# A change to a kernel

A Trainium2 kernel in raw Bass. Each change is traced through the code before it is run; then its result is given, and at the end why.

## The inputs

From the reference program:

~~~python
kernel_name = 'mk_gnn_resnorm_d1_gnn_r8_2c994b'
~~~

The reference program's inputs, by name, type and shape:

~~~text
x: float32 [6250, 64]
src: int32 [206250]
dst: int32 [206250]
edge_attr_64: float32 [206250, 64]
L0_gnn_u: float32 [1, 16]
L0_gnn_W1a: float32 [128, 128]
L0_gnn_b1a: float32 [128]
L0_gnn_W1b: float32 [64, 128]
L0_gnn_b1b: float32 [64]
L0_gnn_W2a: float32 [128, 128]
L0_gnn_b2a: float32 [128]
L0_gnn_W2b: float32 [64, 128]
L0_gnn_b2b: float32 [64]
L0_gnn_Wr: float32 [64, 128]
L0_gnn_br: float32 [64]
~~~

## The kernel

This version passes the check below. Parts that the changes do not touch are left out, as marked.

~~~python
import numpy as np
import concourse.bass as bass
from concourse import mybir
from contextlib import ExitStack
N = 6250
E = 206250
D = 64
H = 128
GE = 512
NQ = 403
NT = 4 * NQ
NBK = 13
BQ = 31
BG = 2 * BQ
NC = 49
CL = NC + 1
R = 3
KC = 120
PART = 65
ROW = R * 3 * PART + 1
RUN = 14
CAP = 128 * RUN
# ... lines 23 to 30 left out
WIN = 64
PB = 13
LEAD = 44
FIRST = -LEAD // 2
# ... lines 35 to 41 stand in the diff
TABLES = BQ * (NBK - 1) - 2
TAILS = TABLES + 4
BIG = 1024.0
MAGIC = 12582912.0
EPS = 1e-5
# ... lines 47 to 53 stand in the diff
HALF = RUN * R // 2
def program(nc, xt, dstr, srcc, dstc, ea, wpk, cst, pos3, out):
    f32, bf16, i32, i16 = mybir.dt.float32, mybir.dt.bfloat16, mybir.dt.int32, mybir.dt.int16
    ALU, ACT, AX = mybir.AluOpType, mybir.ActivationFunctionType, mybir.AxisListType
    region = nc.dram_tensor("region", [ROWS, ROW // 2], i32, kind="Internal").ap()
# ... lines 59 to 62 left out
    with ctx:
        def sb(name, shape, dt=f32):
            return ctx.enter_context(nc.sbuf_tensor(name, shape, dt))
        def pb(name, n):
            return ctx.enter_context(nc.psum_tensor(name, [128, n], f32))
        def sem(name):
            return ctx.enter_context(nc.semaphore(name))
        W = sb("W", [128, W_ALL])
        C = sb("C", [128, C_ALL])
        ident = C[:, C_ID:C_ID + 128]
        pos_of = sb("pos_of", [128, R, 128], i16)
        trib = sb("trib", [128, 128], bf16)
        oneb = sb("oneb", [128, 128], bf16)
# ... lines 76 to 82 stand in the diff
        Wc = sb("Wc", [128, D])
        WRX = sb("WRX", [65, D])
        G = sb("G", [64, D])
        di = sb("di", [128, 4, GE], i32)
        base = sb("base", [128, 4])
        wf = sb("wf", [128, 4])
        wb = sb("wb", [128, 4], i32)
# ... lines 90 to 92 left out
        spi = sb("spi", [1, 4], i32)
        state = sb("state", [1, 8])
        trip = sb("trip", [1, 2], i32)
        baseB = sb("baseB", [128, NQ])
        sc = sb("sc", [128, NT], i32)
# ... lines 98 to 123 stand in the diff
        Dz = sb("Dz", [128, 2, 3, BG])
        S = sb("S", [128, 4, 2, 128], bf16)
        dsum = sb("dsum", [KC, 2, 8])
        dest = sb("dest", [KC, 8 * NDC], i32)
        ntot = sb("ntot", [NC, 1])
# ... lines 129 to 142 left out
        Z = sb("Z", [128, 2, 3, 8, PART])
        Zb = Z[:, :, :, :, :].bitcast(bf16)
        Dzb = Dz[:, :, :, :].bitcast(bf16)
        M = sb("M", [128, 2, 4, R, 128], bf16)
# ... lines 147 to 152 left out
        OH = sb("OH", [128, 2, RUN, R, 128], bf16)
# ... lines 154 to 173 left out
        gw = gbuf[:, :, :].bitcast(i32)
        zero = gw[:, 2, 2048:2048 + ROW // 2]
        HH = pb("HH", 512)
        MS = pb("MS", 512)
        CK = pb("CK", 512)
# ... lines 179 to 185 stand in the diff
            return 128 if b < 3 else NQ - 384
        def quads_of(c):
            return min(CQ, NQ - CQ * c)
        def bank4(n):
            return (PA, PBk)[n // 2 % 2][:, 512 * (n % 2):512 * (n % 2) + 512]
        (p_c, p_w, p_sc, p_f, p_g, p_v, p_k, p_t, p_s, p_P, p_pz, p_pt) = [sem(f"p{i}") for i in range(12)]
        p_xt = [sem(f"p_xt{k}") for k in range(4)]
        p_di = [sem(f"p_di{b}") for b in range(4)]
        def ptiles(n):
            return min(4, NC - 4 * n)
        with nc.Block() as block:
            @block.sync
            def _(e):
                e.dma_start(C[:, :], cst).then_inc(p_c, 16)
# ... lines 200 to 210 left out
            def _(e):
# ... lines 212 to 218 left out
                def fold(k, o, i):
                    e.wait_ge(p_f, k)
                    e.activation(o, i, ACT.Copy).then_inc(p_g, 1)
                fold(1, WRX[0:64, :], HH[0:64, 0:D])
                fold(2, G[:, :], MS[0:64, 0:D])
                for n in range(PB):
                    w = 128 * ptiles(n)
                    e.wait_ge(p_P, n + 1)
                    e.activation(pz(n)[:, 0:w], bank4(n)[:, 0:w], ACT.Copy).then_inc(p_pz, 1)
                fold(4, Wc[:, :], HH[:, 0:D])
                fold(5, WRX[64:65, :], MS[64:65, 0:D])
                e.wait_ge(p_k, 16)
            @block.gpsimd
            def _(e):
                e.memset(Z[:, :, :, :, :], 0.0).then_inc(p_t, 1)
# ... lines 234 to 240 stand in the diff
                e.memset(Dz[:, :, :, :], 0.0)
                e.memset(BS[:, :, :, :, :], 0.0)
                e.memset(ind[:, :], 0.0).then_inc(p_t, 1)
                e.wait_ge(p_t, 2)
                e.memset(ind[:, 62:63], 1.0)
                e.memset(Z[:, :, 1, :, 64:65], 1.0).then_inc(p_t, 1)
            @block.vector
            def _(e):
                turn = [0]
                def then(ins):
                    turn[0] += 1
                    ins.then_inc(p_v, 1)
                    e.wait_ge(p_v, turn[0])
# ... lines 254 to 264 stand in the diff
                for b in range(4):
                    n = rowsof(b)
                    e.wait_ge(p_di[b], 16)
                    e.tensor_reduce(base[0:n, b:b + 1], di[0:n, b, :], AX.X, ALU.min)
                    then(e.tensor_reduce(big[0:n, b:b + 1], di[0:n, b, :], AX.X, ALU.max))
                    e.tensor_tensor(span[0:n, b:b + 1], big[0:n, b:b + 1], base[0:n, b:b + 1], ALU.subtract)
                e.wait_ge(p_w, 16)
                e.tensor_copy(pw[0:64, :, :], W[0:64, None, W_E:W_E + H].to_broadcast([64, 4, H]))
# ... lines 273 to 282 left out
            def _(e):
# ... lines 284 to 287 left out
                e.matmul(HH[:, 0:D], C[0:64, C_ID2:C_ID2 + 2 * D], mid, start=False, stop=True).then_inc(p_f, 1)
                e.matmul(MS[0:64, 0:D], W[0:64, W_RZ:W_RZ + D], mid, start=True, stop=True).then_inc(p_f, 1)
                for n in range(PB):
# ... lines 291 to 294 left out
                    for t in range(ptiles(n)):
                        last = e.matmul(bank4(n)[:, 128 * t:128 * t + 128],
                                        xta[:, 512 * n + 128 * t:512 * n + 128 * t + 128],
                                        W[0:65, W_XA:W_XA + H], start=True, stop=True)
                    last.then_inc(p_P, 1)
                    if n == 8:
                        e.wait_ge(p_s, 1)
                        e.matmul(RK[0:1, 0:128], span[:, 4:5], ident, start=True, stop=True).then_inc(p_f, 1)
# ... lines 303 to 305 left out
                e.matmul(MS[64:65, 0:D], W[0:64, W_BR:W_BR + 1], mid, start=False, stop=True).then_inc(p_f, 1)
        trips = nc.alloc_registers("trips", engines=mybir.ALL_ENGINES)
        nc.regs_mov(trips, 1)
        s_ch = [sem(f"s_ch{i}") for i in range(NB)]
        s_pw = [sem(f"s_pw{i}") for i in range(4)]
        s_sc = [sem(f"s_sc{i}") for i in range(NS)]
        s_gb = [sem(f"s_gb{i}") for i in range(3)]
        s_kw = [sem(f"s_kw{i}") for i in range(4)]
        s_nx = [sem(f"s_nx{i}") for i in range(2)]
# ... lines 315 to 327 stand in the diff
        def block_at(i, lag):
            return (i + lag) // BQ if (i + lag) % BQ == 0 and 0 <= (i + lag) // BQ < NBK else None
        def pe_ranks(i):
# ... lines 331 to 337 stand in the diff
        pe_count = {2 * FIRST - 1: 0}
        for i in range(2 * FIRST, 2 * NP + 4):
            pe_count[i] = pe_count[i - 1] + pe_ranks(i)
        def of_pair(m):
            return min(2, NQ - 2 * m)
# ... lines 343 to 348 left out
        with nc.Fori(0, trips) as _k:
            with nc.Block() as block:
                @block.sync
                def _(e):
# ... lines 353 to 366 left out
                    def load_window(q):
# ... lines 368 to 370 left out
                        e.dma_start(pw[64:128, q % 4, :], ptab[bass.ds(w, WIN), :]).then_inc(s_pw[q % 4], 16)
# ... lines 372 to 404 left out
                def _(e):
# ... lines 406 to 430 left out
                    def permute(q, h, beside=None):
                        P = (PA, PBk)[h]
# ... lines 433 to 437 left out
                        for j in range(R):
                            for t in range(2):
                                last = e.matmul(P[:, 256 * j:256 * j + 3 * PART].rearrange("p (k f) -> p k f", k=3),
# ... lines 441 to 443 left out
                                if (j, t) == (R - 1, 1):
                                    last.then_inc((s_pA, s_pB)[h], 1)
                                if beside is not None and (j, t) in ((0, 1), (2, 0)):
                                    message(beside, 2 * h + j // 2)
                    def rank(i, beside=None):
                        if not pe_ranks(i):
                            for j in range(4 if beside is not None else 0):
                                message(beside, j)
                            return
                        if 0 <= i + 4 < NQ:
# ... lines 454 to 469 stand in the diff
                            e.wait_ge(s_tab, 5)
                        if i == TABLES + 3:
                            e.wait_ge(s_tab, 12)
                        last = None
                        if beside is not None:
                            message(beside, 0)
                        q = i + 42
                        if 0 <= q < NQ:
                            e.wait_ge(s_oc, q // 2 + 1)
                            k = q % BQ
                            last = e.matmul(CK[:, 0:4 * CL], ind[:, 30 - k:158 - k],
                                            OC[:, q % OCN, :, :].rearrange("p t c -> p (t c)"),
                                            start=k == 0, stop=k == BQ - 1)
                        if beside is not None:
# ... lines 484 to 507 stand in the diff
                            e.matmul(RK[:, 0:4 * CL], trib[:, :], OC[:, q % OCN, :, :].rearrange("p t c -> p (t c)"),
                                     start=True, stop=False)
                        if beside is not None:
                            message(beside, 2)
                        if 0 <= q < NQ:
                            last = e.matmul(RK[:, 0:4 * CL], sel[:, k:k + 1].to_broadcast([128, 128]),
                                            BS[:, b % 2, :, :, :].rearrange("p g t c -> p (g t c)"),
# ... lines 515 to 518 left out
                        if 0 <= q < NQ:
                            b = q // BQ
                            e.wait_ge(s_S, q // 2 + 1)
                            for g in range(2):
                                k = 2 * (q % BQ) + g
                                at_g = Q_DEST + 3 * ((2 * q + g) % 8)
                                last = e.matmul(RK[:, at_g:at_g + 3], S[:, q % 4, g, :],
                                                Dzb[:, b % 2, :, 2 * k + 1], start=True, stop=True)
                        if i == TABLES + 1:
                            e.wait_ge(s_tab, 2)
# ... lines 529 to 535 stand in the diff
                            last = e.matmul(RK[:, Q_MORE:Q_MORE + 1], C[0:1, C_ONES:C_ONES + 128], state[0:1, 2:3],
                                            start=True, stop=True)
                        last.then_inc(s_rk, 1)
# ... lines 539 to 557 left out
                    def gather_sum(c):
# ... lines 559 to 562 left out
                        for k in range(RUN):
                            if k % TR == 0:
                                e.wait_ge(s_OHv, 2 * c + k // TR + 1)
                            for j in range(R):
                                last = e.matmul(o, OH[:, c % 2, k, j, :],
                                                gb[:, c % 3, ROW * k + 3 * PART * j:ROW * k + 3 * PART * (j + 1)],
                                                start=k == 0 and j == 0, stop=k == RUN - 1 and j == R - 1)
                        last.then_inc(s_acc, 1)
                    def turn(n):
# ... lines 572 to 574 left out
                        for k in range(in_batch(n)):
                            last = e.transpose(PBk[0:64, 512 * (n % 2) + 128 * k:512 * (n % 2) + 128 * k + 128],
                                               NTb[:, n % 2, k, :], ident)
                        last.then_inc(s_tx, 1)
                    def first(n):
# ... lines 580 to 586 left out
                    def second(n):
# ... lines 588 to 591 left out
                        for k in range(in_batch(n)):
# ... lines 593 to 595 left out
                            last = e.matmul(o, xo[:, n % 2, p], WRX[:, :], start=False, stop=True)
                        last.then_inc(s_y, 1)
# ... lines 598 to 600 left out
                    e.wait_ge(s_r, NP)
                    e.wait_ge(s_tail, 2 * NDC)
# ... lines 603 to 611 left out
                    for n in range((NC - 1 - 6) // 4, NBAT):
                        if n > (NC - 1 - 6) // 4:
                            turn(n)
                        if n > (NC - 1 - 7) // 4:
                            first(n)
# ... lines 617 to 619 left out
                def _(e):
                    def relu(q):
                        e.wait_ge(s_h, q + 1)
# ... lines 623 to 638 stand in the diff
                        if g >= NS:
                            e.wait_ge(s_sc[g % NS], 16 * (g // NS))
                        if g == 0:
                            for b in range(4):
                                e.wait_ge(s_kw[b], 16)
                        P = (PA, PBk)[h]
                        e.activation(stb[:, g % NS, 0:9 * PART].rearrange("p (j f) -> p j f", j=R),
                                     P[0:KC, 0:768].rearrange("p (j f) -> p j f", j=R)[:, :, 0:3 * PART],
                                     ACT.Copy).then_inc((s_eA, s_eB)[h], 1)
# ... lines 648 to 658 stand in the diff
                        if 0 <= m < NP:
                            copy_x(m)
                    def copy_zt(n):
# ... lines 662 to 665 left out
                        e.activation(ZT[0:64, n % 2, 0:w], PBk[0:64, 512 * (n % 2):512 * (n % 2) + w],
                                     ACT.Copy).then_inc(s_zt, 1)
# ... lines 668 to 686 left out
                    def ids(c):
# ... lines 688 to 692 left out
                        e.activation(ids2[:, c % 2, :, :].rearrange("p (k j) u -> p k j u", j=R),
                                     of.to_broadcast([128, RUN, R, 2]), ACT.Copy).then_inc(s_id, 1)
# ... lines 695 to 702 left out
                def _(e):
                    links = [0]
                    def link(ins):
                        links[0] += 1
                        ins.then_inc(s_ch1, 1)
                    def after_link():
                        e.wait_ge(s_ch1, links[0])
                    def windows(b):
                        n = rowsof(b)
                        e.tensor_scalar(wb[0:n, b:b + 1], base[0:n, b:b + 1], float(NX - WIN), None, ALU.min)
                        e.tensor_scalar(wf[0:n, b:b + 1], base[0:n, b:b + 1], float(NX - WIN), None, ALU.min).then_inc(s_sw, 1)
                        e.tensor_scalar(diag[0:n, b, 0:n], C[0:n, C_ID:C_ID + n], base[0:n, b:b + 1], None,
                                        ALU.mult).then_inc(s_dg, 1)
                    def keys(b):
                        n = rowsof(b)
                        e.wait_ge(s_sw, b + 1)
                        e.tensor_scalar(keyb[0:n, b, :], di[0:n, b, :], wf[0:n, b:b + 1], None, ALU.subtract).then_inc(s_key, 1)
# ... lines 720 to 726 stand in the diff
                                        baseB[:, BQ * b:BQ * b + BQ, None].to_broadcast([128, BQ, 4]),
# ... lines 728 to 745 stand in the diff
                        e.tensor_tensor(OC[:, q % OCN:q % OCN + of_pair(m), :, :].rearrange(
                                            "p q t (c u) -> p (q t) c u", u=2),
                                        clsb[:, :].rearrange("p (c u) -> p c u", u=2)[:, None, :, :].to_broadcast(
                                            [128, n, CL // 2, 2]),
                                        cls[:, k:k + n, None, :].to_broadcast([128, n, CL // 2, 2]),
                                        ALU.is_equal).then_inc(s_oc, 1)
# ... lines 752 to 756 left out
                    def rest(m):
                        n = 4 * of_pair(m)
                        e.wait_ge(s_x, m + 1)
                        e.tensor_tensor(Z[:, m % 2, 1, 0:n, 0:D],
                                        MS[:, 0:n * D].rearrange("p (j f) -> p j f", f=D),
                                        Zb[:, m % 2, 0, 0:n, 1:2 * D:2], ALU.subtract).then_inc(s_r, 1)
                    def low(m):
                        n = 4 * of_pair(m)
                        e.wait_ge(s_r, m + 1)
                        e.tensor_tensor(Zb[:, m % 2, 2, 0:n, 1:2 * D:2], Z[:, m % 2, 1, 0:n, 0:D],
                                        Zb[:, m % 2, 1, 0:n, 1:2 * D:2], ALU.subtract).then_inc(s_l, 1)
                    def places(q, h):
                        if h == 0:
                            e.wait_ge(s_dst, q + 1)
                            if q >= 2:
                                e.wait_ge(s_pB, q - 1)
                        for t in (2 * h, 2 * h + 1):
                            last = e.tensor_scalar(M[:, q % 2, t, :, :], pos_of[:, :, :], pos[:, q % 16, t:t + 1], None,
                                                   ALU.is_equal)
                        if h:
                            last.then_inc(s_M, 1)
# ... lines 778 to 824 stand in the diff
                        link(e.tensor_tensor(Dz[0:CL, b % 2, 1, :], Dz[0:CL, b % 2, 0, :], Dzb[0:CL, b % 2, 0, 1::2],
                                             ALU.subtract))
                        after_link()
                        link(e.tensor_tensor(Dzb[0:CL, b % 2, 2, 1::2], Dz[0:CL, b % 2, 1, :], Dzb[0:CL, b % 2, 1, 1::2],
                                             ALU.subtract))
                    def stair(m):
                        q, n = 2 * m, 2 * of_pair(m)
                        e.wait_ge(s_ch1, LINKS * ((q + of_pair(m) - 1) // BQ) + LINKS)
                        if q >= 4:
                            e.wait_ge(s_rk, pe_count[q - 3 - 4])
                        k = 2 * (q % (2 * BQ))
                        e.tensor_tensor(S[0:CL, q % 4:q % 4 + of_pair(m), :, 0:KC].rearrange(
# ... lines 837 to 840 left out
                                        ALU.is_ge).then_inc(s_S, 1)
                    def destinations(q):
                        c = q // 4
                        n = 2 * min(4, NQ - 4 * c)
                        e.tensor_reduce(dsum[:, c % 2, 0:n], RK[0:KC, Q_DEST:Q_DEST + 3 * n].rearrange("p (g k) -> p g k", k=3),
                                        AX.X, ALU.add).then_inc(s_tail, 1)
                        e.wait_ge(s_tail, 2 * c + 1)
# ... lines 848 to 854 stand in the diff
                    def tables():
                        e.tensor_scalar(vrow[:, :], RK[:, Q_OFF:Q_OFF + NC], col(C_14P), None, ALU.is_gt).then_inc(s_tab, 1)
                        e.tensor_reduce(state[0:1, 1:2], RK[0:1, Q_OFT:Q_OFT + NC], AX.X, ALU.max).then_inc(s_tab, 1)
                        e.tensor_copy(ntwo[:, :], RK[0:TP, Q_MORE + 1:Q_MORE + 2]).then_inc(s_tab, 1)
                        e.wait_ge(s_tab, 5)
                        e.tensor_scalar(over[:, :], ntwo[:, :], float(CAP), float(OVER), ALU.is_ge, ALU.mult)
                        e.tensor_tensor(wrow[:, :], vrow[:, :], C[:, C_ROWX:C_ROWX + NC], ALU.mult).then_inc(s_tab, 1)
                        e.wait_ge(s_tab, 6)
                        e.tensor_scalar(idx2[:, :], wrow[:, :], float(ZROW), None, ALU.add).then_inc(s_tab, 1)
                        e.tensor_scalar(state[0:1, 2:3], state[0:1, 1:2], float(CAP), None, ALU.is_gt).then_inc(s_tab, 1)
                        e.wait_ge(s_tab, 8)
                        e.scalar_tensor_tensor(state[0:1, 3:4], state[0:1, 2:3], -1.0, state[0:1, 0:1], ALU.add,
                                               ALU.add).then_inc(s_tab, 1)
                        e.wait_ge(s_tab, 9)
                        e.tensor_copy(state[0:1, 0:1], state[0:1, 3:4])
                        e.scalar_tensor_tensor(state[0:1, 5:6], state[0:1, 3:4], 0.0, state[0:1, 4:5], ALU.is_gt,
                                               ALU.add).then_inc(s_tab, 1)
                        e.wait_ge(s_tab, 10)
                        e.tensor_copy(state[0:1, 4:5], state[0:1, 5:6])
                        e.tensor_copy(trip[0:1, 0:1], state[0:1, 5:6])
                        e.scalar_tensor_tensor(tidx[:, :], C[0:TP, C_TAIL:C_TAIL + TR], ntwo[:, 0:1],
                                               over[:, 0:1].to_broadcast([TP, TR]), ALU.add, ALU.add).then_inc(s_tab, 1)
                    def next_pass():
                        e.tensor_copy(moreB[:, :], RK[:, Q_MORE:Q_MORE + 1]).then_inc(s_tab, 1)
                        e.wait_ge(s_tab, 12)
                        e.tensor_scalar(step64[:, :], moreB[:, :], -float(WIN), float(WIN), ALU.mult, ALU.add).then_inc(s_tab, 1)
                        e.tensor_scalar(kt1[:, 0:1], qs[:, :], float(CAP), moreB[0:CL, :], ALU.add,
                                        ALU.mult).then_inc(s_tab, 1)
# ... lines 883 to 889 stand in the diff
                        e.wait_ge(s_rk, pe_count[i])
                        if 0 <= i + 5 < NQ:
# ... lines 892 to 899 stand in the diff
                            chain_places(block_at(i, 10))
                        if block_at(i, 7) is not None:
                            chain_steps(block_at(i, 7))
# ... lines 903 to 908 left out
                    for b in range(4):
                        keys(b)
                    e.wait_ge(s_bb, 4)
# ... lines 912 to 924 stand in the diff
                        if 0 <= m + 3 < NP:
                            stair(m + 3)
                        if 0 <= 2 * m - 1 < NQ:
                            places(2 * m - 1, 0)
                            places(2 * m - 1, 1)
# ... lines 930 to 940 stand in the diff
                        e.wait_ge(s_id, c + 1)
                        if c >= 2:
                            e.wait_ge(s_acc, c - 1)
                        for h in range(2):
                            e.tensor_tensor(
                                OH[:, c % 2, TR * h:TR * h + TR, :, :].rearrange("p k j (n u) -> p (k j) n u", u=2),
                                lane2[:, None, :, :].to_broadcast([128, HALF, 64, 2]),
                                ids2[:, c % 2, HALF * h:HALF * h + HALF, None, :].to_broadcast([128, HALF, 64, 2]),
                                ALU.is_equal).then_inc(s_OHv, 1)
                    def add(p):
# ... lines 951 to 954 left out
                        e.tensor_tensor(t[:, :, 0:D], t[:, :, 0:D], a[:, 0:n, 0:D], ALU.add).then_inc(s_ad, 1)
                        e.wait_ge(s_ad, 3 * p + 1)
                        e.tensor_tensor(t, t, a[:, 0:n, PART:2 * PART], ALU.add).then_inc(s_ad, 1)
                        e.wait_ge(s_ad, 3 * p + 2)
                        e.tensor_tensor(t, t, a[:, 0:n, 2 * PART:3 * PART], ALU.add).then_inc(s_ad, 1)
                    def mean(n):
# ... lines 961 to 964 left out
                        e.tensor_tensor(bt[:, 0:k, :], W[:, None, W_BB:W_BB + D].to_broadcast([128, k, D]),
                                        t[:, :, D:D + 1].to_broadcast([128, k, D]), ALU.mult).then_inc(s_sw, 1)
# ... lines 967 to 969 left out
                        e.tensor_tensor(ut[:, 0:k, :], bt[:, 0:k, :], t[:, :, 0:D], ALU.add).then_inc(s_sw, 1)
# ... lines 971 to 973 left out
                        e.tensor_tensor(NTb[:, n % 2, 0:k, :], ut[:, 0:k, :],
                                        cnt[:, n % 2, 3, 0:k, None].to_broadcast([128, k, D]), ALU.mult).then_inc(s_nt, 1)
                    def variance(n):
# ... lines 977 to 980 left out
                        e.tensor_reduce(cnt[:, n % 2, 1, 0:k], sq[:, n % 2, 0:k, :], AX.X, ALU.add).then_inc(s_var, 1)
                    def finish(n):
# ... lines 983 to 988 left out
                        e.tensor_tensor(ob[:, n % 3, 0:k, :], (MS, RK)[n % 2][:, 0:D * k].rearrange("p (k f) -> p k f", f=D),
                                        cnt[:, n % 2, 0, 0:k, None].to_broadcast([128, k, D]), ALU.mult).then_inc(s_fin, 1)
# ... lines 991 to 1008 left out
                def _(e):
                    e.memset(zero, 0).then_inc(s_zz, 1)
                    for g in range(2 * NQ):
                        q, h = g // 2, g % 2
                        e.wait_ge((s_eA, s_eB)[h], q + 1)
                        if h == 0 and q % 4 == 0:
                            e.wait_ge(s_tail, 2 * (q // 4) + 2)
# ... lines 1016 to 1018 left out
                        if h == 1 and 0 <= r < TR:
                            if r == 0:
                                e.wait_ge(s_tab, 11)
# ... lines 1022 to 1040 left out
def constants():
# ... lines 1042 to 1045 left out
    c[0:64, C_ID2:C_ID2 + 64] = c[0:64, C_ID2 + 64:C_ID2 + 128] = np.eye(64)
    c[:, C_CLS:C_CLS + CL] = 128.0 * np.arange(CL)
    c[:, C_IOTA:C_IOTA + KC] = np.arange(KC)
    c[:, C_ROT:C_ROT + BG] = 128.0 * (np.arange(BG) % NROT)
    c[0:CL, C_DIFF:C_DIFF + CL] = np.eye(CL) - np.eye(CL, k=1)
    c[:, C_ROWX:C_ROWX + NC] = (STRIDE // RUN) * np.arange(NC)[None, :] + p[:, None] + MARGIN // RUN - ZROW
    c[:, C_TRI:C_TRI + 128] = np.triu(np.ones((128, 128)), 1) + BIG * np.eye(128)
# ... lines 1053 to 1065 stand in the diff
    c[:, C_EPS] = EPS
    return c
def places():
# ... lines 1069 to 1106 left out
~~~

## The check

Each version is built for the chip and then run in the instruction-level simulator with its race detector on. The run must end, and the outputs must be finite and agree with the reference within bounds. A version can fail by a data race, a semaphore race, a deadlock, NaN or inf, wrong values, a read of memory that it has not written, or a refusal by the build. The simulator fills memory that was never written with NaN and refuses most reads of bytes that still belong to an earlier tile. The race detector takes semaphore waits and drains, with what follows from them, as order. Queue order serves between TensorE's matmuls and transposes, except in the row-tile case below; on another engine it does not order a compute instruction's write after an earlier compute instruction's read, whatever the distance. It also counts as data races, when nothing orders them, two engines on one PSUM bank and 32-partition quadrant, reads included; two matmuls from different row tiles of one tiling mode into one bank and quadrant; and two Pool instructions in which different Q7 cores both read or both write the same 16 partitions, the cores being counted from each operand's start partition. A wait on an engine's compute instruction covers its earlier compute instructions. Most reads of SBUF or PSUM bytes last written under another tensor's name are refused, padding included.

## Change 1, to the kernel above

~~~diff
--- before.py
+++ after.py
@@ -35,7 +35,9 @@
 OCN = 40
 NB = 3
 CQ = 2
-LINKS = 20
+PARTS = 5
+LINKS = 12
+COPIES = 2
 NP = -(-NQ // 2)
 NDC = -(-NQ // 4)
 NS = 8
@@ -47,7 +49,7 @@
 TW = 65
 W_E, W_XA, W_1B, W_2O, W_2B, W_RZ, W_RX, W_B2A, W_B2B, W_BR, W_BB, W_ALL = (
     0, 128, 256, 320, 448, 576, 640, 768, 769, 770, 771, 835)
-C_ID, C_MID, C_ID2, C_CLS, C_IOTA, C_ROT, C_DIFF, C_ROWX, C_TRI, C_TRI50, C_SEL, C_LANE, C_ONES, C_P64, C_KT, C_14P, C_DC, C_MASK, C_TAIL, C_EPS, C_TWO, C_ALL = (
+C_ID, C_MID, C_ID2, C_CLS, C_IOTA, C_ROT, C_DIFF, C_ROWX, C_TRI, C_TRI50, C_SEL, C_LANE, C_ONES, C_P64, C_KT, C_14P, C_DC, C_NEVER, C_TAIL, C_EPS, C_TWO, C_ALL = (
     0, 128, 192, 320, 370, 490, 552, 602, 651, 779, 829, 891, 1019, 1147, 1148, 1149, 1150, 1151, 1152, 1166, 1168, 1266)
 TR = RUN // 2
 TP = 2 * NC
@@ -76,7 +78,8 @@
         tri50 = sb("tri50", [CL, CL], bf16)
         sel = sb("sel", [128, BQ], bf16)
         ind = sb("ind", [128, 192], bf16)
-        idb = sb("idb", [64, BQ], bf16)
+        rotb = sb("rotb", [1, BG], bf16)
+        tri51 = sb("tri51", [CL, CL], bf16)
         clsb = sb("clsb", [128, CL], bf16)
         iotab = sb("iotab", [CL, KC], bf16)
         laneb = sb("laneb", [128, 128], bf16)
@@ -98,26 +101,19 @@
         dc = sb("dc", [128, NT], i32)
         lid = sb("lid", [128, 4 * 4 * BQ])
         cls = sb("cls", [128, 2 * 4 * BQ, 2], bf16)
-        kd = sb("kd", [128, 4 * BQ])
-        off_lo = sb("off_lo", [128, 4 * BQ])
-        off_any = sb("off_any", [128, 4 * BQ])
+        kd = sb("kd", [128, 4 * BQ], i32)
+        off_any = sb("off_any", [128, 4 * BQ], i32)
         hi = sb("hi", [128, 4 * BQ], i32)
         OC = sb("OC", [128, OCN, 4, CL], bf16)
         pos = sb("pos", [128, 16, 4])
         kt1 = sb("kt1", [CL, BG])
-        kt2 = sb("kt2", [CL, BG])
-        kc = sb("kc", [CL, BG])
         kcb = sb("kcb", [CL, BG], bf16)
         oneg = sb("oneg", [CL, BG])
-        run_in = sb("run_in", [CL, BG])
+        run_in = sb("run_in", [CL, 2, BG])
         at = sb("at", [CL, BG])
-        inside = sb("inside", [CL, BG])
-        end = sb("end", [CL, BG])
-        use = sb("use", [CL, BG])
-        dd = sb("dd", [CL, 4, BG])
-        carry = sb("carry", [CL, 2])
+        dd = sb("dd", [CL, 3, BG])
+        carry = sb("carry", [CL, 1])
         qs = sb("qs", [CL, 1])
-        offs = sb("offs", [CL, 2, BG])
         offs2 = sb("offs2", [CL, 2 * BG, 2], bf16)
         cntS = sb("cntS", [64, 4, CL], bf16)
         BS = sb("BS", [128, 2, 2, 2, CL], bf16)
@@ -179,7 +175,7 @@
         PA = pb("PA", 1024)
         PBk = pb("PBk", 1024)
         RK = pb("RK", 512)
-        Q_OFT, Q_OFF, Q_DEST, Q_MORE = 200, 400, 464, 490
+        Q_OFT, Q_OFI, Q_OFF, Q_DEST, Q_MORE = 200, 300, 400, 464, 490
         def col(c, p=128):
             return C[0:p, c:c + 1]
         def rowsof(b):
@@ -234,7 +230,6 @@
                 e.memset(T[:, :, :], 0.0)
                 e.memset(stg[:, :, :], 0.0)
                 e.memset(oneg[:, :], 1.0)
-                e.memset(carry[:, :], 0.0)
                 e.memset(qs[:, :], 0.0)
                 e.memset(state[:, :], 1.0)
                 e.memset(S[:, :, :, :], 0.0)
@@ -254,11 +249,15 @@
                 e.memset(span[:, :], 0.0)
                 then(e.memset(base[:, :], 0.0))
                 e.memset(oneb[:, :], 1.0)
+                e.memset(cntS[32:64, 1::2, :], 0.0)
+                e.memset(cntS[32:64, 0::2, :], 1.0)
                 e.wait_ge(p_c, 16)
                 e.tensor_copy(trib[:, :], C[:, C_TRI:C_TRI + 128])
                 e.tensor_copy(tri50[:, :], C[0:CL, C_TRI50:C_TRI50 + CL])
                 e.tensor_copy(sel[:, :], C[:, C_SEL:C_SEL + BQ])
-                e.tensor_copy(idb[32:32 + BQ, :], C[32:32 + BQ, C_ID + 32:C_ID + 32 + BQ])
+                e.tensor_copy(rotb[:, :], C[0:1, C_ROT:C_ROT + BG])
+                e.tensor_copy(carry[:, :], C[0:CL, C_NEVER:C_NEVER + 1])
+                e.tensor_tensor(tri51[:, :], C[0:CL, C_TRI50:C_TRI50 + CL], C[0:CL, C_ID:C_ID + CL], ALU.add)
                 e.tensor_copy(clsb[:, :], C[:, C_CLS:C_CLS + CL])
                 e.tensor_copy(iotab[:, :], C[0:CL, C_IOTA:C_IOTA + KC])
                 e.tensor_copy(laneb[:, :], C[:, C_LANE:C_LANE + 128])
@@ -315,13 +314,13 @@
         s_ob = [sem(f"s_ob{i}") for i in range(3)]
         s_xo = [sem(f"s_xo{i}") for i in range(2)]
         (s_key, s_dg, s_bb, s_bc, s_zz,
-         s_idx, s_oc, s_rk, s_ch1, s_S, s_dst, s_tab, s_tail,
+         s_idx, s_oc, s_rk, s_ch1, s_cc, s_S, s_dst, s_tab, s_tail,
          s_oh, s_h, s_relu, s_msg, s_x, s_r, s_l, s_M, s_pA, s_pB, s_eA, s_eB,
          s_OHv, s_acc, s_ad, s_nt, s_tx, s_zt, s_z1, s_r1, s_y, s_sq, s_var, s_rt, s_fin, s_sw, s_zr, s_zs, s_id) = [
-            sem(f"s{i}") for i in range(42)]
+            sem(f"s{i}") for i in range(43)]
         again = [*s_ch, *s_pw, *s_sc, *s_gb, *s_kw, *s_nx, *s_ob, *s_xo,
                  s_key, s_dg, s_bb, s_bc, s_zz,
-                 s_idx, s_oc, s_rk, s_ch1, s_S, s_dst, s_tab, s_tail,
+                 s_idx, s_oc, s_rk, s_ch1, s_cc, s_S, s_dst, s_tab, s_tail,
                  s_oh, s_h, s_relu, s_msg, s_x, s_r, s_l, s_M, s_pA, s_pB, s_eA, s_eB,
                  s_OHv, s_acc, s_ad, s_nt, s_tx, s_zt, s_z1, s_r1, s_y, s_sq, s_var, s_rt, s_fin, s_sw, s_zr, s_zs, s_id]
         TURNS = range(FIRST, NP + 2)
@@ -331,7 +330,7 @@
             return (0 <= i + 42 < NQ or 0 <= i + 5 < NQ or 0 <= i + 4 < NQ or block_at(i, 11) is not None
                     or block_at(i, 10) is not None or block_at(i, 7) is not None or i in (TABLES + 1, TABLES + 2))
         def dve_ranks(i):
-            return (0 <= i + 5 < NQ or block_at(i, 12) is not None or block_at(i, 11) is not None
+            return (0 <= i + 5 < NQ or block_at(i, 11) is not None
                     or block_at(i, 10) is not None or block_at(i, 7) is not None
                     or (0 <= i + 4 < NQ and ((i + 4) % 4 == 3 or i + 4 == NQ - 1))
                     or i in (TABLES + 1, TABLES + 2))
@@ -454,16 +453,16 @@
                             e.wait_ge(s_dst, i + 5)
                         b = block_at(i - 1, 12)
                         if b is not None:
-                            e.wait_ge(s_ch1, LINKS * b + 2)
+                            e.wait_ge(s_cc, COPIES * b + 2)
                         b = block_at(i - 1, 11)
                         if b is not None:
-                            e.wait_ge(s_ch1, LINKS * b + 3)
+                            e.wait_ge(s_ch1, LINKS * b + 1)
                         b = block_at(i - 1, 10)
                         if b is not None:
-                            e.wait_ge(s_ch1, LINKS * b + 7)
+                            e.wait_ge(s_ch1, LINKS * b + 6)
                         b = block_at(i - 1, 7)
                         if b is not None:
-                            e.wait_ge(s_ch1, LINKS * b + 18)
+                            e.wait_ge(s_ch1, LINKS * b + 10)
                         if 0 <= i + 3 < NQ and (i + 3) % 4 == 3:
                             e.wait_ge(s_tail, 2 * ((i + 3) // 4) + 1)
                         if i == TABLES + 2:
@@ -484,24 +483,28 @@
                             message(beside, 1)
                         b = block_at(i, 11)
                         if b is not None:
-                            e.wait_ge(s_ch1, LINKS * b + 2)
+                            e.wait_ge(s_cc, COPIES * b + 1)
                             for g in range(2):
                                 for t in range(2):
                                     last = e.matmul(RK[0:CL, Q_OFF + g:Q_OFF + BG:2],
-                                                    cntS[32:32 + BQ, 2 * g + t, :], idb[32:32 + BQ, :],
+                                                    cntS[32:64, 2 * g + t, :], sel[32:64, :],
                                                     start=t == 0, stop=t == 1)
                         b = block_at(i, 10)
                         if b is not None:
-                            e.wait_ge(s_ch1, LINKS * b + 6)
+                            e.wait_ge(s_ch1, LINKS * b + 2)
                             e.matmul(RK[0:CL, Q_OFF:Q_OFF + BG], tri50[:, :], kcb[:, :], start=True, stop=True)
+                            e.matmul(RK[0:CL, Q_OFI:Q_OFI + BG], tri51[:, :], kcb[:, :], start=True, stop=False)
+                            e.matmul(RK[0:CL, Q_OFI:Q_OFI + BG], oneb[0:1, 0:CL], rotb[:, :], start=False, stop=True)
                             for g in range(2):
                                 last = e.matmul(RK[0:BQ, Q_OFT + CL * g:Q_OFT + CL * g + CL],
                                                 kcb[:, g::2], tri50[:, :], start=True, stop=True)
                         b = block_at(i, 7)
                         if b is not None:
-                            e.wait_ge(s_ch1, LINKS * b + 17)
-                            last = e.matmul(RK[0:CL, Q_OFF:Q_OFF + BG], C[0:CL, C_DIFF:C_DIFF + CL], dd[:, 3, :],
-                                            start=True, stop=True)
+                            e.wait_ge(s_ch1, LINKS * b + 9)
+                            e.matmul(RK[0:CL, Q_OFF:Q_OFF + BG], C[0:CL, C_DIFF:C_DIFF + CL], dd[:, 2, :],
+                                     start=True, stop=False)
+                            last = e.matmul(RK[0:CL, Q_OFF:Q_OFF + BG], C[0:1, C_ID:C_ID + CL],
+                                            C[0:1, C_ROT:C_ROT + BG], start=False, stop=True)
                         q = i + 5
                         if 0 <= q < NQ:
                             b, k = q // BQ, q % BQ
@@ -529,7 +532,7 @@
                             e.matmul(RK[:, Q_OFF:Q_OFF + NC], C[0:NC, C_ONES:C_ONES + 128], dgn[:, :], start=True, stop=True)
                             e.matmul(RK[0:TP, Q_MORE + 1:Q_MORE + 2], C[0:NC, C_TWO:C_TWO + TP], ntot[:, :],
                                      start=True, stop=True)
-                            last = e.matmul(RK[0:1, Q_OFT:Q_OFT + NC], carry[0:NC, NBK % 2:NBK % 2 + 1],
+                            last = e.matmul(RK[0:1, Q_OFT:Q_OFT + NC], run_in[0:NC, (NBK - 1) % 2, BG - 1:BG],
                                             C[0:NC, C_ID:C_ID + NC], start=True, stop=True)
                         if i == TABLES + 2:
                             e.wait_ge(s_tab, 8)
@@ -623,16 +626,26 @@
                         if q >= 2:
                             e.wait_ge(s_msg, q // 2)
                         e.activation(hT[:, q % 2, :], HH[:, :], ACT.Relu).then_inc(s_relu, 1)
+                    def copy_id(m):
+                        n = 4 * of_pair(m)
+                        if m >= 2:
+                            e.wait_ge(s_pB, 2 * m - 2)
+                        e.wait_ge(s_idx, PARTS * ((2 * m + of_pair(m) - 1) // BQ) + PARTS)
+                        k = 8 * m % (16 * BQ)
+                        e.activation(Z[:, m % 2, 0, 0:n, D], lid[:, k:k + n], ACT.Copy)
                     def copy_x(m):
                         n = 4 * of_pair(m)
                         e.wait_ge(s_msg, m + 1)
-                        if m >= 2:
-                            e.wait_ge(s_pB, 2 * m - 2)
                         e.activation(Z[:, m % 2, 0, 0:n, 0:D],
-                                     MS[:, 0:n * D].rearrange("p (j f) -> p j f", f=D), ACT.Copy)
-                        e.wait_ge(s_idx, 6 * ((2 * m + of_pair(m) - 1) // BQ) + 6)
-                        k = 8 * m % (16 * BQ)
-                        e.activation(Z[:, m % 2, 0, 0:n, D], lid[:, k:k + n], ACT.Copy).then_inc(s_x, 1)
+                                     MS[:, 0:n * D].rearrange("p (j f) -> p j f", f=D), ACT.Copy).then_inc(s_x, 1)
+                    def copy_chain(i):
+                        b = block_at(i, 12)
+                        if b is not None:
+                            e.wait_ge(s_rk, pe_count[i])
+                            e.activation(cntS[32:32 + BQ, :, :], CK[32:32 + BQ, 0:4 * CL].rearrange(
+                                "p (t c) -> p t c", t=4), ACT.Copy).then_inc(s_cc, 1)
+                            e.activation(BS[32:32 + BQ, b % 2, :, 1, :], CK[32:32 + BQ, 0:4 * CL].rearrange(
+                                "p (g t c) -> p g t c", g=2, t=2)[:, :, 0, :], ACT.Copy).then_inc(s_cc, 1)
                     def evict(q, h):
                         g = 2 * q + h
                         e.wait_ge((s_pA, s_pB)[h], q + 1)
@@ -648,11 +661,15 @@
                     for m in TURNS:
                         if 0 <= 2 * m < NQ:
                             relu(2 * m)
+                        copy_chain(2 * m - 1)
                         if 0 <= 2 * m - 3 < NQ:
                             evict(2 * m - 3, 0)
                             evict(2 * m - 3, 1)
                         if 0 <= 2 * m + 1 < NQ:
                             relu(2 * m + 1)
+                        copy_chain(2 * m)
+                        if 0 <= m < NP:
+                            copy_id(m)
                         if 0 <= 2 * m - 2 < NQ:
                             evict(2 * m - 2, 0)
                             evict(2 * m - 2, 1)
@@ -720,7 +737,7 @@
                     def index(b):
                         n = 4 * BQ
                         s, d = sc[:, n * b:n * b + n], dc[:, n * b:n * b + n]
-                        m = 6 * b
+                        m = PARTS * b
                         if b >= 4:
                             e.wait_ge(s_x, (BQ * (b - 3) + 1) // 2)
                         e.tensor_tensor(kd[:, :].rearrange("p (q t) -> p q t", t=4), d.rearrange("p (q t) -> p q t", t=4),
@@ -728,18 +745,15 @@
                                         ALU.subtract).then_inc(s_idx, 1)
                         e.tensor_scalar(hi[:, :], s, 0x7F80, None, ALU.bitwise_and).then_inc(s_idx, 1)
                         e.wait_ge(s_idx, m + 1)
-                        e.tensor_scalar(off_lo[:, :], kd[:, :], 0.0, None, ALU.is_lt).then_inc(s_idx, 1)
+                        e.tensor_scalar(off_any[:, :], kd[:, :], 0x7FC0, None, ALU.bitwise_and).then_inc(s_idx, 1)
                         e.wait_ge(s_idx, m + 2)
                         e.tensor_tensor(lid[:, n * (b % 4):n * (b % 4) + n], s, hi[:, :], ALU.subtract).then_inc(s_idx, 1)
                         e.wait_ge(s_idx, m + 3)
-                        e.scalar_tensor_tensor(off_any[:, :], kd[:, :], float(WIN - 1), off_lo[:, :], ALU.is_gt,
-                                               ALU.add).then_inc(s_idx, 1)
-                        e.wait_ge(s_idx, m + 5)
-                        e.scalar_tensor_tensor(cls[:, n * (b % 2):n * (b % 2) + n, :], off_any[:, :, None].to_broadcast([128, n, 2]), float(128 * NC),
+                        e.scalar_tensor_tensor(cls[:, n * (b % 2):n * (b % 2) + n, :], off_any[:, :, None].to_broadcast([128, n, 2]), float(128 * NC / WIN),
                                                hi[:, :, None].to_broadcast([128, n, 2]), ALU.mult, ALU.max).then_inc(s_idx, 1)
                     def classes(m):
                         q, n = 2 * m, 4 * of_pair(m)
-                        e.wait_ge(s_idx, 6 * ((q + of_pair(m) - 1) // BQ) + 6)
+                        e.wait_ge(s_idx, PARTS * ((q + of_pair(m) - 1) // BQ) + PARTS)
                         if q >= OCN:
                             e.wait_ge(s_rk, pe_count[q - OCN - 4])
                         k = 4 * (q % (2 * BQ))
@@ -778,47 +792,26 @@
                     def positions(q):
                         e.tensor_reduce(pos[:, q % 16, :], RK[:, 0:4 * CL].rearrange("p (t c) -> p t c", t=4), AX.X,
                                         ALU.max).then_inc(s_dst, 1)
-                    def chain_copy(b):
-                        link(e.tensor_copy(cntS[32:32 + BQ, :, :], CK[32:32 + BQ, 0:4 * CL].rearrange(
-                            "p (t c) -> p t c", t=4)))
-                        if b >= 2:
-                            e.wait_ge(s_rk, pe_count[BQ * (b - 1) - 1 - 5])
-                        link(e.tensor_copy(BS[32:32 + BQ, b % 2, :, 1, :], CK[32:32 + BQ, 0:4 * CL].rearrange(
-                            "p (g t c) -> p g t c", g=2, t=2)[:, :, 0, :]))
                     def chain_counts(b):
-                        link(e.tensor_scalar(kt1[:, :], RK[0:CL, Q_OFF:Q_OFF + BG], 1.0 / 3, 0.3267, ALU.mult, ALU.add))
+                        link(e.tensor_scalar(kt1[:, :], RK[0:CL, Q_OFF:Q_OFF + BG], 1.0 / 3, MAGIC, ALU.mult, ALU.add))
                         after_link()
-                        link(e.tensor_scalar(kt2[:, :], kt1[:, :], MAGIC, None, ALU.add))
-                        after_link()
-                        link(e.tensor_scalar(kc[:, :], kt2[:, :], MAGIC, None, ALU.subtract))
-                        after_link()
-                        link(e.tensor_copy(kcb[:, :], kc[:, :]))
+                        link(e.tensor_scalar(kcb[:, :], kt1[:, :], MAGIC, None, ALU.subtract))
                     def chain_places(b):
-                        e.tensor_copy(offs[:, b % 2, :], RK[0:CL, Q_OFF:Q_OFF + BG])
-                        e.tensor_copy(offs2[:, BG * (b % 2):BG * (b % 2) + BG, :], RK[0:CL, Q_OFF:Q_OFF + BG, None].to_broadcast([CL, BG, 2]))
+                        first = carry[:, 0:1] if b == 0 else run_in[:, (b - 1) % 2, BG - 1:BG]
+                        link(e.tensor_copy(offs2[:, BG * (b % 2):BG * (b % 2) + BG, :],
+                                           RK[0:CL, Q_OFF:Q_OFF + BG, None].to_broadcast([CL, BG, 2])))
                         link(e.tensor_copy(BS[0:BQ, b % 2, :, :, :], RK[0:BQ, Q_OFT:Q_OFT + 2 * CL].rearrange(
                             "p (g c) -> p g c", g=2)[:, :, None, :].to_broadcast([BQ, 2, 2, CL])))
+                        link(e.tensor_tensor_scan(run_in[:, b % 2, :], oneg[:, :], kcb[:, :], first, ALU.mult, ALU.add))
+                        after_link()
+                        link(e.scalar_tensor_tensor(dd[:, 0, :], run_in[:, b % 2, :], C[0:CL, C_DC:C_DC + 1],
+                                                    RK[0:CL, Q_OFI:Q_OFI + BG], ALU.add, ALU.subtract))
                     def chain_runs(b):
+                        link(e.tensor_tensor(at[:, :], run_in[:, b % 2, :], kcb[:, :], ALU.subtract))
                         after_link()
-                        link(e.tensor_tensor_scan(run_in[:, :], oneg[:, :], kc[:, :], 0.0, ALU.mult, ALU.add))
+                        link(e.scalar_tensor_tensor(dd[:, 1, :], at[:, :], float(CAP), dd[:, 0, :], ALU.is_lt, ALU.mult))
                         after_link()
-                        link(e.scalar_tensor_tensor(at[:, :], run_in[:, :], carry[:, b % 2:b % 2 + 1], kc[:, :], ALU.add,
-                                                    ALU.subtract))
-                        link(e.tensor_tensor(carry[:, (b + 1) % 2:(b + 1) % 2 + 1], carry[:, b % 2:b % 2 + 1],
-                                             run_in[:, BG - 1:BG], ALU.add))
-                        after_link()
-                        link(e.tensor_scalar(inside[:, :], at[:, :], float(CAP), C[0:CL, C_MASK:C_MASK + 1], ALU.is_lt,
-                                             ALU.mult))
-                        link(e.tensor_tensor(end[:, :], at[:, :], kc[:, :], ALU.add))
-                        link(e.tensor_tensor(dd[:, 0, :], at[:, :], offs[:, b % 2, :], ALU.subtract))
-                        after_link()
-                        link(e.scalar_tensor_tensor(use[:, :], end[:, :], 0.0, inside[:, :], ALU.is_gt, ALU.mult))
-                        link(e.scalar_tensor_tensor(dd[:, 1, :], dd[:, 0, :], C[0:CL, C_DC:C_DC + 1],
-                                                    C[0:CL, C_ROT:C_ROT + BG], ALU.add, ALU.subtract))
-                        after_link()
-                        link(e.tensor_tensor(dd[:, 2, :], dd[:, 1, :], use[:, :], ALU.mult))
-                        after_link()
-                        link(e.tensor_tensor(dd[:, 3, :], dd[:, 2, :], C[0:CL, C_ROT:C_ROT + BG], ALU.add))
+                        link(e.scalar_tensor_tensor(dd[:, 2, :], run_in[:, b % 2, :], 0.0, dd[:, 1, :], ALU.is_gt, ALU.mult))
                     def chain_steps(b):
                         link(e.tensor_copy(Dz[0:CL, b % 2, 0, :], RK[0:CL, Q_OFF:Q_OFF + BG]))
                         after_link()
@@ -848,7 +841,7 @@
                         e.tensor_scalar(dest[:, 8 * c:8 * c + n], dsum[:, c % 2, 0:n], col(C_KT, KC), None,
                                         ALU.add).then_inc(s_tail, 1)
                     def totals():
-                        e.tensor_scalar(ntot[:, :], carry[0:NC, NBK % 2:NBK % 2 + 1], 0.0, float(CAP), ALU.max,
+                        e.tensor_scalar(ntot[:, :], run_in[0:NC, (NBK - 1) % 2, BG - 1:BG], 0.0, float(CAP), ALU.max,
                                         ALU.min).then_inc(s_tab, 1)
                         e.wait_ge(s_tab, 1)
                         e.tensor_scalar(dgn[:, :], C[0:NC, C_ID:C_ID + NC], ntot[:, 0:1], None, ALU.mult).then_inc(s_tab, 1)
@@ -883,7 +876,8 @@
                         e.wait_ge(s_tab, 14)
                         e.tensor_scalar(base[:, :], base[:, :], step64[:, 0:1], None, ALU.add)
                         e.tensor_copy(qs[:, :], kt1[:, 0:1])
-                        e.tensor_scalar(carry[:, 0:1], kt1[:, 0:1], -1.0, None, ALU.mult).then_inc(s_tab, 1)
+                        e.tensor_scalar(carry[:, :], kt1[:, 0:1], -1.0, C[0:CL, C_NEVER:C_NEVER + 1], ALU.mult,
+                                        ALU.add).then_inc(s_tab, 1)
                     def ranks(i):
                         if not dve_ranks(i):
                             return
@@ -892,8 +886,6 @@
                             positions(i + 5)
                         if 0 <= i + 4 < NQ and ((i + 4) % 4 == 3 or i + 4 == NQ - 1):
                             destinations(i + 4)
-                        if block_at(i, 12) is not None:
-                            chain_copy(block_at(i, 12))
                         if block_at(i, 11) is not None:
                             chain_counts(block_at(i, 11))
                         if block_at(i, 10) is not None:
@@ -912,13 +904,19 @@
                     e.tensor_copy(baseB[:, :], RK[:, 0:NQ]).then_inc(s_bc, 1)
                     e.wait_ge(s_bc, 1)
                     e.wait_ge(p_sc, 32)
+                    def busy(i):
+                        return (0 <= i + 4 < NQ and ((i + 4) % 4 == 3 or i + 4 == NQ - 1)) or any(
+                            block_at(i, lag) is not None for lag in (11, 10, 7))
+                    index(0)
                     for m in TURNS:
                         ranks(2 * m - 1)
+                        if 0 <= m + LEAD // 2 < NP and not busy(2 * m - 1):
+                            classes(m + LEAD // 2)
                         if 0 <= m - 1 < NP:
+                            rest(m - 1)
+                            low(m - 1)
                             places(2 * m - 2, 0)
                             places(2 * m - 2, 1)
-                            rest(m - 1)
-                            low(m - 1)
                         if 0 <= m + 1 < NP:
                             onehot(m + 1)
                         ranks(2 * m)
@@ -930,11 +928,11 @@
                         for i in (2 * m - 1, 2 * m):
                             if block_at(i, 10) is not None:
                                 chain_runs(block_at(i, 10))
-                        for i in (2 * m + LEAD, 2 * m + LEAD + 1):
-                            if i % BQ == 0 and i < NQ:
+                        if 0 <= m + LEAD // 2 < NP and busy(2 * m - 1):
+                            classes(m + LEAD // 2)
+                        for i in (2 * m + LEAD + 2, 2 * m + LEAD + 3):
+                            if i % BQ == 0 and 0 < i < NQ:
                                 index(i // BQ)
-                        if 0 <= m + LEAD // 2 < NP:
-                            classes(m + LEAD // 2)
                         if 2 * m == TABLES:
                             totals()
                     def same_node(c):
@@ -1053,13 +1051,14 @@
     c[0:CL, C_TRI50:C_TRI50 + CL] = np.triu(np.ones((CL, CL)), 1)
     c[0:BQ, C_SEL:C_SEL + BQ] = R * np.eye(BQ)
     c[32:32 + BQ, C_SEL:C_SEL + BQ] = np.eye(BQ)
+    c[32 + BQ, C_SEL:C_SEL + BQ] = 1.0
     c[:, C_LANE:C_LANE + 128] = p
     c[:, C_ONES:C_ONES + 128] = 1.0
     c[:, C_P64] = p % 64
     c[:, C_KT] = p + TRASH
     c[:, C_14P] = RUN * p
     c[:, C_DC] = STRIDE * p + MARGIN - TRASH
-    c[0:NC, C_MASK] = 1.0
+    c[NC:CL, C_NEVER] = 1e6
     c[0:TP, C_TAIL:C_TAIL + TR] = (STRIDE * (p[0:TP, None] % NC) + MARGIN + TR * (p[0:TP, None] // NC)
                                    + np.arange(TR))
     c[0:NC, C_TWO:C_TWO + TP] = np.tile(np.eye(NC), 2)
~~~

### Trace

1. Hunks in order:
   - Constants: `PARTS = 5`, `LINKS = 12`, `COPIES = 2`; C_MASK becomes C_NEVER.
   - Buffers: `rotb` and `tri51` are new. `kd` and `off_any` become int32. `run_in` gets two slots, `dd` three, `carry` one column. `kt2`, `kc`, `offs`, `end` and `use` go. RK gains Q_OFI = 300.
   - Prologue: the carry memset leaves Pool. Vector now fills cntS rows 32:64, rotb, carry and tri51.
   - Semaphores: `s_cc` is added and the count becomes 43.
   - `dve_ranks` drops lag 12.
   - TensorE: new wait values, a 32-row cntS matmul, two OFI matmuls and an added rot matmul.
   - ScalarE: `copy_id` is split from `copy_x`, and `copy_chain` is new.
   - Vector: `index` and the chain are rewritten; rest/low, `classes` and `index` move.
   - Constants array: `sel` row 63 is 1 and C_NEVER row 49 is 1e6.

2. Names and space. The s-tuple holds 5 + 9 + 12 + 17 = 43 names, and `again` contains `s_cc`. SBUF shrinks. RK holds OFT 200..299, OFI 300..361, OFF 400..461 and DEST 464..487, all disjoint inside 512 columns.

3. Links per block:
   - counts 1, 2; places 3 (offs2), 4 (BS), 5 (scan), 6 (dd0); runs 7, 8, 9; steps 10, 11, 12. This agrees with LINKS = 12.
   - TensorE waits +1 after lag 11 (kt1 read RK), +2 before using kcb, and +6 after lag 10. Link 6 is the last RK read there. It waits +9 before `dd[:, 2, :]` and +10 after the Dz copy. All match.

4. Does ScalarE's CK copy race? For block b the last CK matmul has q = 31b+30, so i = 31b-12. `copy_chain` waits `pe_count[i]`. The next CK matmul is at i = 31b-11, after `e.wait_ge(s_cc, COPIES * b + 2)`. For b = 0, i = -12 runs in turn -6; for b = 1, i = 19 in turn 10 as 2m-1; for b = 12, i = 360 in turn 180. The removed wait was `pe_count[BQ*(b-1)-1-5]` = pe_count[31b-37]. The new 31b-12 is later, and the old cntS read at 31b-42 is also covered. Vector's BS rows 0:31 are written at lag 10, after `pe_count[31b-10]`. That edge holds too.

5. Row 63. cntS row 63 is 1 for even slots and 0 for odd, and the copies write only 32:63. With sel row 63 = 1 each group sum is c+1. Rounding (c+1)/3 gives 0,1,1,1,2 for c = 0..4, the ceiling of c/3. The other user of sel multiplies it by BS row 63. That row is memset to 0 and never written by the printed copies, so it adds nothing.

6. Chain algebra.
   - OFI = off + kc + rot, since tri51 is inclusive. rot is a multiple of 128, at most 61*128, exact in bf16.
   - dd0 = run_in + DC - OFI = at - off + DC - rot, the old dd1.
   - Row 49 starts at 1e6, so `is_lt` CAP gives 0, as the mask did. C_DIFF takes v[c] - v[c-1], so a rot common to all rows survives only in row 0. `C[0:1, C_ID:C_ID+CL]` adds exactly that.
   - totals reads run_in slot (13-1)%2 = 0, column 61: block 12's end, the old carry.

7. PSUM accumulation. OFI goes start=True then start=False with no other start in RK between, and the rot pair is the same. The Trainium skill's PSUM page says a first matmul clears the bits of the whole bank in its quadrants. Later OFT starts come after OFI is complete and do not erase data. Could the K=1 matmuls at row 0 clash with the K=32 one at row 32? They are at different ranks, separated by Vector's reads and the +1, +2 and +10 waits.

8. Vector hazards. The scan reads kcb (link 2), reached through s_rk and TensorE's own +2 wait. dd0 follows `after_link` (5). `at` reads run_in and kcb, both already waited for. dd1 waits 7, which covers dd0 at 6; dd2 waits 8. The previous run_in slot is a block old and is covered by the same waits.

9. index. Increments are kd 1, hi 2, off_any 3, lid 4, cls 5; the waits +1, +2 and +3 fit. kd in 0..63 masks to 0. 64..6249 and -6249..-1 leave at least 64, and 64*98 = 6272 = class 49. Larger values match no class: such an edge has no BIG term, and its counts stay well below 1024, so it should match no slot (the pos_of fill is left out). The padding values of dstc are left out too. hi is at most 6272, so max is right.

10. index placement. index(0) is before the loop; index(1) runs at m = -8 (2m+47 = 31). classes(15), covering q = 30 and 31, runs at m = -7 and waits 10. Before index(1), classes(14) has waited 5, so kd, hi and off_any reads are finished. lid reuse waits `(31(b-3)+1)//2` on s_x. `copy_id` precedes the incrementing `copy_x` on ScalarE, so its read is included.

11. copy_id. It waits `s_pB` 2m-2 before either write to Z slot m%2, the value evict(2m-3, 1) already waited for. copy_x comes later on the same engine. rest(m-1), moved earlier, waits s_x = m, and that follows copy_id(m-1)'s wait of 2m-4, covering permute(2m-5), the old reader.

12. Deadlock question. classes(m+22) waits `pe_count[2m+44-44]` = pe_count[2m], now before places(2m-2). What does TensorE's rank(2m) need?
    - s_oc m+22, from the previous turn's classes(m+21).
    - s_dst 2m+5, from ranks(2m-1), just done.
    - s_S m+3, from stair(m+2), the previous turn.
    - dd2, from chain_runs in turn m-1.
    - s_cc, from ScalarE after relu(2m).

    None is behind classes. If TensorE issued permute(2m-2) ahead of rank(2m), it would wait for `s_M` and close a cycle. TensorE's turn loop is left out. ScalarE places evict(2m-3) mid-turn and evict(2m-2) late, which fits rank(2m) first but does not prove it.

13. copy_chain(2m-1) sits behind relu(2m), which needs pair m-1's messages. copy_x(m-1) already waited for those in the previous turn. copy_chain(2m) sits behind relu(2m+1), and Vector's ranks(2m+1) belongs to the next turn. No printed line closes a cycle.

14. next_pass: carry = -kt1 + NEVER keeps row 49 near 1e6, and the result stays exact in fp32.

15. Weighing. No fault follows from the printed lines. The riskiest new access is ScalarE's read of CK and write of BS, closed by `e.wait_ge(s_rk, pe_count[i])` with TensorE's `s_cc` wait. The remaining risk is the hidden TensorE order in step 12. The forecast is a pass.

Verdict before the run: it passes the check (chance of passing: 77 in 100).

### Result

The version passed the check.

## Why change 1 passed

A near version failed with a data race:

~~~text
PsumBankConflict: PSUM bank conflict (core 0): Activation READ(RK) and the earlier DVE READ(RK) both use PSUM bank 7, partitions 0-31, and nothing orders them: the earlier instruction is DVE instruction #81 and engine Activation is only synchronized with DVE instructions through #80.
Prior Instruction I-29087 : DVE TensorCopy wait:S[s7]>=33 out=[dt.bfloat16@offs2_set:[[248, 50], [1, 124]]] in=[dt.float32@RK_set+400:[[512, 50], [1, 62], [0, 2]]]  update:S[s8]++1
Current Instruction I-24034 : ACT Activation wait:S[s7]>=33 out=[dt.bfloat16@BS_set:[[400, 31], [1, 200]]] in=[dt.float32@RK_set+200:[[512, 31], [50, 2], [0, 2], [1, 50]], 0, 1, 0] func=ActivationFunctionType.Copy  update:S[s9]++1
~~~

From that version to this one (the hunks that bear on the fault; 2 others are left out):

~~~diff
--- before.py
+++ after.py
@@ -460,9 +460,8 @@
                         b = block_at(i - 1, 10)
                         if b is not None:
-                            e.wait_ge(s_ch1, LINKS * b + 5)
-                            e.wait_ge(s_cc, COPIES * b + 3)
+                            e.wait_ge(s_ch1, LINKS * b + 6)
                         b = block_at(i - 1, 7)
                         if b is not None:
-                            e.wait_ge(s_ch1, LINKS * b + 9)
+                            e.wait_ge(s_ch1, LINKS * b + 10)
                         if 0 <= i + 3 < NQ and (i + 3) % 4 == 3:
                             e.wait_ge(s_tail, 2 * ((i + 3) // 4) + 1)
@@ -648,10 +647,4 @@
                             e.activation(BS[32:32 + BQ, b % 2, :, 1, :], CK[32:32 + BQ, 0:4 * CL].rearrange(
                                 "p (g t c) -> p g t c", g=2, t=2)[:, :, 0, :], ACT.Copy).then_inc(s_cc, 1)
-                        b = block_at(i, 10)
-                        if b is not None:
-                            e.wait_ge(s_rk, pe_count[i])
-                            e.activation(BS[0:BQ, b % 2, :, :, :], RK[0:BQ, Q_OFT:Q_OFT + 2 * CL].rearrange(
-                                "p (g c) -> p g c", g=2)[:, :, None, :].to_broadcast([BQ, 2, 2, CL]),
-                                ACT.Copy).then_inc(s_cc, 1)
                     def evict(q, h):
                         g = 2 * q + h
@@ -808,4 +801,6 @@
                         link(e.tensor_copy(offs2[:, BG * (b % 2):BG * (b % 2) + BG, :],
                                            RK[0:CL, Q_OFF:Q_OFF + BG, None].to_broadcast([CL, BG, 2])))
+                        link(e.tensor_copy(BS[0:BQ, b % 2, :, :, :], RK[0:BQ, Q_OFT:Q_OFT + 2 * CL].rearrange(
+                            "p (g c) -> p g c", g=2)[:, :, None, :].to_broadcast([BQ, 2, 2, CL])))
                         link(e.tensor_tensor_scan(run_in[:, b % 2, :], oneg[:, :], kcb[:, :], first, ALU.mult, ALU.add))
                         after_link()
~~~

The likeliest place to break was the read of `RK` after the lag-10 matmuls. The check counts two engines on one PSUM bank and 32-partition quadrant as a race, reads included. The Trainium skill's PSUM page gives the same rule, measured on trn2, so a semaphore that only announces the matmul is not enough.

In the near version, `copy_chain` on ScalarE read `RK[0:BQ, Q_OFT:Q_OFT + 2 * CL]` while Vector's `offs2` copy read `RK[0:CL, Q_OFF:Q_OFF + BG]`. The message shows both with `wait:S[s7]>=33`, which is `s_rk`. They update `s8` (`s_ch1`) and `s9` (`s_cc`), and neither waits for the other's update, so nothing orders the two reads in bank 7, partitions 0-31.

Here `link(e.tensor_copy(BS[0:BQ, b % 2, :, :, :], RK[0:BQ, ...` stands in `chain_places`, on Vector beside the `offs2` copy, so this pair no longer spans two engines. TensorE's next rank is held by `e.wait_ge(s_ch1, LINKS * b + 6)`, which covers links 3, 4 and 6, the RK reads of `chain_places`. What ScalarE still takes in `copy_chain` comes from `CK`, after `e.wait_ge(s_rk, pe_count[i])`, and TensorE's next `CK` matmul waits for `COPIES * b + 2`.

The trace in hindsight. The forecast was right. Steps 3 and 4 carry it: step 3 puts the BS copy at Vector's link 4 and TensorE's wait at link 6, and step 4 closes the `CK` copies. Neither asks whether ScalarE and Vector read one bank together, the risk the near version shows, so the closure is partial.

Step 12 is false in "now before places(2m-2)". That holds only under `not busy(2m-1)`; for even m in range, 2m+3 leaves 3 modulo 4, `busy` is true, and `classes` comes later in the turn. Its needs for rank(2m) recount correctly.

Steps 9 and 12 rested partly on left-out lines: the `pos_of` fill, the padding of `dstc` and TensorE's turn loop. The pass settles them for the simulator.

To carry over. When copies out of PSUM are moved to another engine, check for each whether the first engine still reads the same bank and 32-partition quadrant after the same matmul wait. Two reads need an order between them too.
